# A change to a kernel

A Trainium2 kernel in Tile. Each change is traced through the code before it is run; then its result is given, and at the end why.

## The inputs

The reference program's inputs, by name, type and shape:

~~~text
L0_attn_x: float32 [4, 512, 256]
L0_attn_norm1_w: float32 [256]
L0_attn_wq: float32 [256, 128]
L0_attn_wk: float32 [256, 128]
L0_attn_wv: float32 [256, 256]
L0_attn_w_ig: float32 [256, 8]
L0_attn_b_ig: float32 [8]
L0_attn_w_fg: float32 [256, 8]
L0_attn_b_fg: float32 [8]
L0_attn_w_og: float32 [256, 256]
L0_attn_mh_w: float32 [256]
L0_attn_w_out: float32 [256, 256]
L0_attn_norm2_w: float32 [256]
L0_attn_w_gate: float32 [256, 1024]
L0_attn_w_up: float32 [256, 1024]
L0_attn_w_down: float32 [1024, 256]
L0_ffn_Wg: float32 [704, 256]
L0_ffn_Wu: float32 [704, 256]
L0_ffn_Wd: float32 [256, 704]
L0_ffn_Wr: float32 [8, 256]
L0_ffn_Ag: float32 [8, 16, 256]
L0_ffn_Bg: float32 [8, 704, 16]
L0_ffn_Au: float32 [8, 16, 256]
L0_ffn_Bu: float32 [8, 704, 16]
L0_ffn_Ad: float32 [8, 16, 704]
L0_ffn_Bd: float32 [8, 256, 16]
L1_attn_weight_qkv: float32 [768, 256]
L1_attn_weight_out: float32 [256, 256]
L1_ffn_w_gate: float32 [256, 1024]
L1_ffn_w_up: float32 [256, 1024]
L1_ffn_w_down: float32 [1024, 256]
~~~

## The kernel

This version passes the check below. Parts that the changes do not touch are left out, as marked.

~~~python
from contextlib import ExitStack
import concourse.bass as bass
import concourse.tile as tile
from concourse import mybir
from concourse.masks import make_identity
from concourse._compat import with_exitstack
F32 = mybir.dt.float32
AF = mybir.ActivationFunctionType
ALU = mybir.AluOpType
AX = mybir.AxisListType
P = 128
B, S, D = 4, 512, 256
NJ = S // P
KD = D // P
H, DQK, DV = 8, 16, 32
FF, NF = 1024, 1024 // P
DFF = 704
FCH = [(c * P, min(P, DFF - c * P)) for c in range((DFF + P - 1) // P)]
NFC = len(FCH)
E, R, K_TOP = 8, 16, 2
CAP = 15.0
LORA_SCALE = 2.0
AH, ADH = 16, 16
LOWEST = -3.0e38
FAR = 3.0e4
@with_exitstack
def layers_kernel(ctx: ExitStack, tc: tile.TileContext, io: dict, out: bass.AP):
    nc = tc.nc
    x_d = io["x"]
    const = ctx.enter_context(tc.tile_pool(name="const", bufs=1))
    wts = ctx.enter_context(tc.tile_pool(name="wts", bufs=1))
    xres = ctx.enter_context(tc.tile_pool(name="xres", bufs=1))
    dram = ctx.enter_context(tc.tile_pool(name="dram", bufs=2, space=bass.MemoryType.DRAM))
    psum = ctx.enter_context(tc.tile_pool(name="psum", bufs=1, space=bass.MemoryType.PSUM))
    count = [0]
    def new(pool, shape, tag, bufs=None, dtype=F32):
        count[0] += 1
        kw = {} if bufs is None else {"bufs": bufs}
        return pool.tile(shape, dtype, tag=tag, name=f"{tag}_{count[0]}", **kw)
    def mm_ps(name):
        count[0] += 1
        return psum.tile([P, 512], F32, tag="mm", bufs=7, name=f"{name}_{count[0]}")
    def acc_ps():
        return new(psum, [P, 512], "acc", 1)
    class InOrder:
        def __init__(self, engine):
            self.engine = engine
        def __getattr__(self, name):
            f = getattr(self.engine, name)
            def run(*args, **kw):
                return tc.keep_in_program_order(f(*args, **kw))
            return run
    pe, dve, act, pool = (InOrder(e) for e in (nc.tensor, nc.vector, nc.scalar, nc.gpsimd))
    class Flow:
        def __init__(self):
            self.now, self.streams = 0.0, []
        def add(self, gen, wait=0.0):
            self.streams.append([self.now + wait, gen])
        def step(self, s):
            wait = next(s[1], None)
            if wait is None:
                self.streams.remove(s)
            else:
                s[0] = self.now + wait
        def catch_up(self):
            while True:
                due = [s for s in self.streams if s[0] <= self.now]
                if not due:
                    return
                self.step(min(due, key=lambda s: s[0]))
        def until(self, done):
            while not done():
                s = min(self.streams, key=lambda s: s[0])
                self.now = max(self.now, s[0])
                self.step(s)
    flow = Flow()
    def mm(out, lhsT, rhs, start, stop, at_once=1):
        n = 1
        for m in out.shape[1:]:
            n *= m
        flow.now += 2 * max(0.107, n * 0.00084) / at_once
        pe.matmul(out, lhsT, rhs, start=start, stop=stop)
    def transpose(out, in_, eye):
        flow.now += 0.11
        pe.transpose(out, in_, eye)
    def load(t, src):
        nc.sync.dma_start(out=t, in_=src)
        return t
    def weight(name, n, tag=None, width=None):
        d = io[name]
        kk = d.shape[0] // P
        t = new(wts, [P, width or kk * n], tag or name)[:, 0 : kk * n].rearrange(
            "p (k n) -> p k n", n=n)
        return load(t, d.rearrange("(k p) n -> p k n", p=P))
    def column(name):
        t = new(const, [P, KD], name)
        return load(t, io[name].rearrange("(k p) -> p k", p=P))
    x_sb = []
    def load_x(j):
        t = new(xres, [P, B, D], f"x{j}")
        x_sb.append(load(t, x_d[:, j * P : (j + 1) * P, :].rearrange("b p d -> p b d")))
    load_x(0)
    norm1_c = column("norm1_w")
# ... lines 104 to 117 left out
    wguT = new(wts, [P, 2, KD, DFF], "wguT")
    for n, name in enumerate(("WgT", "WuT")):
        load(wguT[:, n, :, :], io[name].rearrange("(k p) n -> p k n", p=P))
    lora = new(wts, [P, 2 * DFF + NFC * E * R], "lora")
# ... lines 122 to 135 left out
    w_down = weight("w_down", D)
    for j in range(2, NJ):
        load_x(j)
    ident = new(const, [P, P], "ident")
    make_identity(nc, ident)
    ones = new(const, [B * H, P], "ones")
    nc.gpsimd.memset(ones, 1.0)
    mhalf = new(const, [P, B * H], "mhalf")
    nc.gpsimd.memset(mhalf, -0.5)
    parity = new(const, [P, 2], "parity")
    nc.vector.tensor_reduce(
        parity, ident.rearrange("p (a b c) -> p b a c", a=4, b=2, c=16), AX.XY, ALU.add
    )
    nc.vector.tensor_scalar_mul(parity, parity, DQK**-0.5)
    before = new(const, [P, E, E], "before")
    nc.gpsimd.memset(before, 1.0)
    nc.gpsimd.affine_select(
        out=before, in_=before, pattern=[[1, E], [-1, E]], compare_op=ALU.is_gt,
        fill=0.0, base=0, channel_multiplier=0,
    )
    late = new(const, [P, P], "late")
    nc.gpsimd.memset(late, 0.0)
    nc.gpsimd.affine_select(
        out=late, in_=late, pattern=[[1, P]], compare_op=ALU.is_ge, fill=FAR, base=0,
        channel_multiplier=-1)
    own_head = new(const, [P, H, DV + 1], "own_head")
    nc.gpsimd.memset(own_head, 1.0)
    for base, step in ((0, -DQK), (DQK - 1, DQK)):
        nc.gpsimd.affine_select(
            out=own_head, in_=own_head, pattern=[[step, H], [0, DV + 1]], compare_op=ALU.is_ge,
            fill=0.0, base=base, channel_multiplier=1 if step < 0 else -1)
    def inv_sqrt(o, i):
        n = i.shape[1]
        pool.tensor_tensor(out=o, in0=i, in1=mhalf[:, 0:n], op=ALU.pow)
    def layernorm(pool, x, xn):
        stats = new(pool, [P, NJ, 6], "stats", 2)
        mv = new(pool, [P, NJ, 2], "mv", 2)
        rstd = new(pool, [P, NJ], "rstd", 2)
        for j in range(NJ):
            dve.bn_stats(stats[:, j, :], x[:, j, :])
            dve.bn_aggr(mv[:, j, :], stats[:, j, :])
        dve.tensor_scalar(rstd, mv[:, :, 1], 1e-5, None, ALU.add)
        inv_sqrt(rstd, rstd)
        for j in range(NJ):
            dve.tensor_scalar(
                xn[:, j, :], x[:, j, :], mv[:, j, 0:1], rstd[:, j : j + 1], ALU.subtract, ALU.mult
            )
        return mv, rstd
    def transposed(src, dst, k, scale=None):
        pt = mm_ps("pt")
        for i in range(B):
            transpose(pt[:, i * P : (i + 1) * P], src(i, k), ident)
        if scale is None:
            act.copy(dst[:, k, :], pt)
        else:
            act.mul(dst[:, k, :], pt, scale[:, k : k + 1])
    def project(ps, w, xT, lo, n):
        for k in range(KD):
            mm(ps[0:n, :], w[:, k, lo : lo + n], xT[:, k, :], start=(k == 0), stop=(k == KD - 1))
    with ExitStack() as l0:
        wk0 = l0.enter_context(tc.tile_pool(name="l0", bufs=1))
        sm = l0.enter_context(tc.tile_pool(name="l0s", bufs=1))
        HB = H * B
        W = H * (DV + 1)
        def tmp():
            return new(wk0, [P, 512], "tmp", 7)
        def cols_of(i):
            return slice(i * P, (i + 1) * P)
        def by_head(t):
            return t.rearrange("p (h d) -> p h d", h=H)
        carry = {}
        state = [new(wk0, [P, H, DV + 1], f"state{b}") for b in range(B)]
        xns, rrs, xnTs, h2Ts, routes = {}, {}, {}, {}, {}
        attended, routed, mixed, added, passed = set(), set(), set(), set(), {-1}
        def front(j):
            xn = new(wk0, [P, B, D], "xn", 2)
            mv, rstd = layernorm(sm, x_sb[j], xn)
            rr = new(sm, [P, B], "rr", 2)
            dve.tensor_tensor(rr, rstd, rstd, ALU.mult)
            dve.tensor_tensor(rr, rr, mv[:, :, 1], ALU.mult)
            dve.tensor_scalar(rr, rr, 1e-6, None, ALU.add)
            inv_sqrt(rr, rr)
            yield 6
            xnT = new(wk0, [P, KD, S], "xnT", 2)
            for k in range(KD):
                transposed(lambda i, k: xn[:, i, k * P : (k + 1) * P], xnT, k)
                yield 0
            xns[j], rrs[j], xnTs[j] = xn, rr, xnT
            yield 3
            lg = mm_ps("lg")
            for b in range(B):
                for k in range(KD):
                    mm(lg[:, b * E : (b + 1) * E], xnT[:, k, cols_of(b)], wrT[:, k, :],
                       start=(k == 0), stop=(k == KD - 1))
            yield 1
            pr = new(sm, [P, B, E], "pr")
            dve.tensor_copy(pr, lg[:, 0 : B * E].rearrange("p (b e) -> p b e", e=E))
            st = new(sm, [P, B], "pst")
            dve.tensor_reduce(st, pr, AX.X, ALU.max)
            dve.tensor_tensor(pr, pr, st.unsqueeze(2).to_broadcast([P, B, E]), ALU.subtract)
            act.activation(pr, pr, AF.Exp)
            yield 3
            dve.tensor_reduce(st, pr, AX.X, ALU.add)
            dve.reciprocal(st, st)
            dve.tensor_tensor(pr, pr, st.unsqueeze(2).to_broadcast([P, B, E]), ALU.mult)
            own = pr.unsqueeze(3).to_broadcast([P, B, E, E])
            other = pr.unsqueeze(2).to_broadcast([P, B, E, E])
            gt, eq = (tmp()[:, 0 : B * E * E].rearrange("p (b e f) -> p b e f", e=E, f=E)
                      for _ in range(2))
            dve.tensor_tensor(gt, other, own, ALU.is_gt)
            dve.tensor_tensor(eq, other, own, ALU.is_equal)
            dve.tensor_tensor(
                eq, eq, before.unsqueeze(1).to_broadcast([P, B, E, E]), ALU.mult)
            dve.tensor_tensor(gt, gt, eq, ALU.add)
            rank = new(sm, [P, B, E], "rank")
            dve.tensor_reduce(rank, gt, AX.X, ALU.add)
            routes[j] = pr, rank
            routed.add(j)
        def mlstm(j):
            xn, rr, xb = xns[j], rrs[j], x_sb[j]
            first, last = j == 0, j == NJ - 1
            hin = new(wk0, [P, B, D], "normed")
            for i in range(B):
                act.mul(hin[:, i, :], xn[:, i, :], rr[:, i : i + 1])
            yield 2.5
            hinT = new(wk0, [P, KD, S], "featT", 2)
            for k in range(KD):
                transposed(lambda i, k: hin[:, i, k * P : (k + 1) * P], hinT, k, norm1_c)
                yield 0
            yield 2.5
            va = new(wk0, [P, B, H, DV + 1], "va")
            pool.memset(va[:, :, :, DV : DV + 1], 1.0)
            gz = new(sm, [P, B, 2 * H], "gz")
            for b in range(B):
                vp = mm_ps("vp")
                for k in range(KD):
                    mm(vp[:, 0 : D + 2 * H], hinT[:, k, cols_of(b)], wvg[:, k, :],
                       start=(k == 0), stop=(k == KD - 1))
                dve.tensor_tensor(gz[:, b, :], vp[:, D : D + 2 * H], gate_b, ALU.add)
                act.copy(va[:, b, :, 0:DV], by_head(vp[:, 0:D]))
                yield 0
            act.activation(gz, gz, AF.Tanh, scale=1.0 / CAP)
            fa = new(sm, [P, B, H], "fa")
            act.activation(fa, gz[:, :, H : 2 * H], AF.Abs, scale=CAP)
            fu = new(sm, [P, B, H], "fu")
            act.activation(fu, fa, AF.Exp, scale=-1.0)
            q_ps = mm_ps("q_ps")
            project(q_ps, wq, hinT, 0, P)
            qm = new(wk0, [P, 2, S], "qm")
            for s in range(2):
                dve.tensor_scalar_mul(qm[:, s, :], q_ps, parity[:, s : s + 1])
            while j - 1 not in passed:
                yield 0.5
            if not first:
                qs = new(wk0, [P, S], "qs")
                act.mul(qs, q_ps, DQK**-0.5)
            yield 0
            k_ps = mm_ps("k_ps")
            project(k_ps, wk, hinT, 0, P)
            kT = new(wk0, [P, S], "kT")
            act.copy(kT, k_ps)
            yield 1
            lg = new(sm, [P, 2, H, B], "lg")
            lf = lg[:, 0, :, :].rearrange("p h b -> p b h")
            dve.tensor_scalar_mul(
                lg[:, 1, :, :].rearrange("p h b -> p b h"), gz[:, :, 0:H], CAP)
            fz = new(sm, [P, B, H], "fz")
            dve.tensor_scalar(fz, fu, 2.0, None, ALU.add)
            dve.reciprocal(fz, fz)
            dve.tensor_tensor(fz, fz, fu, ALU.mult)
            fz2 = new(sm, [P, B, H], "fz2")
            dve.tensor_tensor(fz2, fz, fz, ALU.mult)
            fp = new(sm, [P, B, H], "fp")
            dve.tensor_scalar_mul(fp, fz2, 1.0 / 17.0)
            for n in range(15, 1, -2):
# ... lines 311 to 314 left out
            yield 0.8
            hr = new(wk0, [P, B, H, DV + 1], "hr")
            if not first:
                for b in range(B):
                    h_ps = mm_ps("h_ps")
                    mm(h_ps[:, 0:W], qs[:, cols_of(b)], state[b].rearrange("p h d -> p (h d)"),
                       start=True, stop=True)
                    act.copy(hr[:, b, :, :], by_head(h_ps[:, 0:W]))
            yield 1.5
            r_ps = mm_ps("r_ps")
            for n in range(2):
                transpose(
                    r_ps[0:HB, n * P : (n + 1) * P], lg[:, n, :, :].rearrange("p h b -> p (h b)"),
                    ident)
            f_row = new(sm, [HB, P], "f_row", 2)
            dve.tensor_tensor_scan(
                f_row, ones[:, 0:1].to_broadcast([HB, P]), r_ps[0:HB, 0:P],
                0.0 if first else carry["F"], ALU.mult, ALU.add)
            g_row = new(sm, [HB, P], "g_row")
            dve.tensor_tensor(g_row, r_ps[0:HB, P : 2 * P], f_row, ALU.subtract)
            m_row = new(sm, [HB, P], "m_row", 2)
            dve.tensor_tensor_scan(
                m_row, g_row, g_row, LOWEST if first else carry["M"], ALU.max, ALU.max)
            fm_row = new(sm, [HB, P], "fm_row")
            dve.tensor_tensor(fm_row, f_row, m_row, ALU.add)
            carry["F"], carry["M"] = f_row[:, P - 1 : P], m_row[:, P - 1 : P]
            if not last:
                m_end = new(sm, [HB, HB], "m_end")
                dve.tensor_scalar_mul(m_end, ident[0:HB, 0:HB], carry["M"])
            m_dram = new(dram, [HB, P], "m_dram")
            nc.sync.dma_start(out=m_dram, in_=m_row)
            by_parity = m_dram.rearrange("(r s b) t -> s r (b t)", s=2, b=B)
            ct = []
            for s in range(2):
                t = new(wk0, [P, H // 2, S], "ct", 2)
                nc.sync.dma_start(out=t, in_=by_parity[s].partition_broadcast(P))
                ct.append(t)
            yield 3
            t_ps = mm_ps("t_ps")
# ... lines 354 to 375 left out
                dve.tensor_tensor(dec[:, sub_n, :, :], carry["all"], m_all, ALU.subtract)
# ... lines 377 to 379 left out
            def spread_dec(n, b):
                return dec[:, n, :, b : b + 1].to_broadcast([P, H, DV + 1])
# ... lines 382 to 503 left out
                yp = mm_ps("yp")
# ... lines 505 to 531 left out
            h2Ts[j] = h2T
        def add_down(xb, bp, terms):
            yp = mm_ps("yp")
            for i in range(2):
                for n, (a, lo, w) in enumerate(terms):
                    mm(yp[:, i * D : (i + 1) * D], a[:, lo + i * P : lo + (i + 1) * P], w,
                       start=(n == 0), stop=(n == len(terms) - 1))
                    if n % 4 == 3:
                        yield 0
            xv = xb[:, bp : bp + 2, :].rearrange("p b d -> p (b d)")
            dve.tensor_tensor(xv, yp, xv, ALU.add)
        def mlp(j):
            h2T, xb = h2Ts[j], x_sb[j]
            aT = []
            for f in range(NF):
                gp, up = mm_ps("gp"), mm_ps("up")
                project(gp, w_gate, h2T, f * P, P)
                sl = tmp()
                act.activation(sl, gp, AF.Silu)
                yield
                project(up, w_up, h2T, f * P, P)
                aT.append(new(wk0, [P, S], "hid", 10))
                dve.tensor_tensor(aT[f], up, sl, ALU.mult)
                yield
            def down():
                for bp in range(0, B, 2):
                    yield from add_down(
                        xb, bp, [(aT[f], bp * P, w_down[:, f, :]) for f in range(NF)])
                added.add(j)
            flow.add(down(), 2.0)
        def experts(j):
            T = S // 2
            xnT, xb = xnTs[j], x_sb[j]
            pr, rank = routes[j]
            def spread(src):
                t = tmp().rearrange("p (b e r) -> p b e r", e=E, r=R)
                pool.tensor_copy(t, src.unsqueeze(3).to_broadcast([P, B, E, R]))
                yield
                ps = mm_ps("spread")
                for b in range(B):
                    transpose(
                        ps[:, cols_of(b)], t[:, b, :, :].rearrange("p e r -> p (e r)"), ident)
                return ps
            def base_of(half, c):
                f0, n = FCH[c]
                ps = mm_ps("base_ps")
                for m in range(2):
                    for k in range(KD):
                        mm(ps[0:n, m * T : (m + 1) * T], wguT[:, m, k, f0 : f0 + n],
                           xnT[:, k, half * T : (half + 1) * T], start=(k == 0),
                           stop=(k == KD - 1))
                base = new(wk0, [P, 2, T], "base", 2)
                act.copy(base[0:n, :, :], ps[0:n, :].rearrange("p (m t) -> p m t", m=2))
                return base
            low = []
            for n, w in enumerate((agT, auT)):
                lp = mm_ps("lp")
                project(lp, w, xnT, 0, P)
                t = tmp()
                act.mul(t, lp, LORA_SCALE)
                low.append(t)
                yield
            rank_ps = yield from spread(rank)
            rankT = new(wk0, [P, S], "rankT")
            act.copy(rankT, rank_ps)
            bases = [base_of(0, 0)]
            yield
            w_ps = yield from spread(pr)
            wT = new(wk0, [P, S], "wT")
            act.mul(wT, w_ps, LORA_SCALE)
            for n in range(2):
                own = new(wk0, [P, K_TOP, S], f"low{n}")
                for s in range(K_TOP):
                    dve.scalar_tensor_tensor(
                        own[:, s, :], rankT, float(s), low[n], ALU.is_equal, ALU.mult)
                low[n] = own
            def slots(t):
                return t.rearrange("p (s n) -> p s n", s=K_TOP)
            order = [(half, c) for half in range(2) for c in range(NFC)]
            ended = set()
            def project_down(dps, c, he):
                n = FCH[c][1]
                mm(dps, adT[0:n, c, :], he[0:n, :], start=(c == 0), stop=(c == NFC - 1))
            def finish(half, dps, pending, hb):
                here = slice(half * T, (half + 1) * T)
# ... lines 617 to 625 left out
                dve.tensor_tensor(t, dps, t, ALU.mult)
                dw = new(wk0, [P, T], "dw", 1)
                dve.tensor_tensor(dw, slots(t)[:, 0, :], slots(t)[:, 1, :], ALU.add)
                ended.add(half)
                yield 2
                terms = [(hb[c // 2][0:n, c % 2, :], 0, wdT[0:n, c, :])
                         for c, (_, n) in enumerate(FCH)]
                yield from add_down(xb, 2 * half, [*terms, (dw, 0, bdT)])
                if half == 1:
                    mixed.add(j)
            for i, (half, c) in enumerate(order):
                here = slice(half * T, (half + 1) * T)
                f0, n = FCH[c]
                if c == 0:
                    hb, pending = [], []
                base = bases.pop(0)
                if i + 1 < len(order):
                    bases.append(base_of(*order[i + 1]))
                    yield
                both = []
                for m, w in enumerate((bgT, buT)):
                    ps = mm_ps("delta")
                    mm(slots(ps)[0:n, :, :], w[:, f0 : f0 + n], low[m][:, :, here],
                       start=True, stop=True)
                    t = tmp()
                    dve.tensor_tensor(
                        slots(t)[0:n, :, :], slots(ps)[0:n, :, :],
                        base[0:n, m : m + 1, :].to_broadcast([n, K_TOP, T]), ALU.add)
                    both.append(t)
                    if m == 0:
                        act.activation(t[0:n, :], t[0:n, :], AF.Silu)
                    yield
                sl = new(wk0, [P, T], "sl", 2)
                act.activation(sl[0:n, :], base[0:n, 0, :], AF.Silu)
                if c % 2 == 0:
                    hb.append(new(wk0, [P, 2, T], "hid", 10))
                pool.tensor_tensor(
                    out=hb[c // 2][0:n, c % 2, :], in0=sl[0:n, :], in1=base[0:n, 1, :], op=ALU.mult)
                g, u = both
                pool.tensor_tensor(out=u[0:n, :], in0=u[0:n, :], in1=g[0:n, :], op=ALU.mult)
                pending.append((c, u))
                if len(pending) > 2:
                    if c == 2:
                        flow.until(lambda: half == 0 or 0 in ended)
                        dps = acc_ps()
                    project_down(dps, *pending.pop(0))
                    yield
                if c == NFC - 1:
                    flow.add(finish(half, dps, pending, hb))
                    yield
        def main():
            for j in range(NJ):
                flow.until(lambda: j in routed and (j == 0 or j - 1 in mixed))
                if j + 1 < NJ:
                    flow.add(following(j + 1))
                yield from experts(j)
                if j > 0:
                    flow.until(lambda: j - 1 in attended)
                    yield from mlp(j - 1)
            flow.until(lambda: NJ - 1 in attended)
            yield from mlp(NJ - 1)
        def following(j):
            yield 30
            while j >= 2 and j - 2 not in attended:
                yield 0.5
            yield from front(j)
        def attention_of_all():
            for j in range(NJ):
                while j not in xnTs or (j >= 2 and j - 2 not in added):
                    yield 0.5
                yield from mlstm(j)
                attended.add(j)
        flow.add(front(0))
        flow.add(attention_of_all())
        for _ in main():
            flow.catch_up()
        flow.until(lambda: not flow.streams)
    pe, dve, act, pool = nc.tensor, nc.vector, nc.scalar, nc.gpsimd
    qkvT = weight("qkvT", 3 * D, "WdT")
    f_gate = weight("f_gate", FF, "wguT", 4 * DFF)
    f_up = weight("f_up", FF, "lora", 2 * DFF + NFC * E * R)
    f_down = weight("f_down", D, "w_gate")
    aoT = weight("aoT", D, "w_out")
    with ExitStack() as l1:
        wk1 = l1.enter_context(tc.tile_pool(name="l1", bufs=2))
        sm = l1.enter_context(tc.tile_pool(name="l1s", bufs=2))
        def tmp1(tag, bufs):
            return new(wk1, [P, 512], tag, bufs)
        def attention(xT):
            q = new(wk1, [P, B, D], "q", 1)
            k = new(wk1, [P, B, D], "k", 1)
            v = new(wk1, [P, B, D], "v", 1)
            for l in range(B):
                qk_ps, v_ps = mm_ps("qk_ps"), mm_ps("v_ps")
                for ps, lo, n in ((qk_ps, 0, 2 * D), (v_ps, 2 * D, D)):
                    for kk in range(KD):
                        mm(ps[:, 0:n], xT[:, kk, l * P : (l + 1) * P], qkvT[:, kk, lo : lo + n],
                           start=(kk == 0), stop=(kk == KD - 1))
                nc.scalar.mul(q[:, l, :], qk_ps[:, 0:D], ADH**-0.5)
                nc.scalar.copy(k[:, l, :], qk_ps[:, D : 2 * D])
                nc.vector.tensor_copy(v[:, l, :], v_ps[:, 0:D])
            sc = new(sm, [P, B, B, AH], "sc")
            nc.gpsimd.memset(sc, LOWEST)
            for l in range(B):
                pd = new(wk1, [P, B, D], "pd")
                m = l + 1
                nc.gpsimd.tensor_tensor(
                    out=pd[:, 0:m, :], in0=k[:, 0:m, :],
                    in1=q[:, l : l + 1, :].to_broadcast([P, m, D]), op=ALU.mult)
                nc.vector.tensor_reduce(
                    sc[:, l, 0:m, :], pd[:, 0:m, :].rearrange("p m (h d) -> p m h d", d=ADH),
                    AX.X, ALU.add)
            st = new(sm, [P, B, AH], "st")
            by_m = sc.rearrange("p l m h -> p l h m")
            nc.vector.tensor_reduce(st, by_m, AX.X, ALU.max)
            stb = st.unsqueeze(2).to_broadcast([P, B, B, AH])
            nc.vector.tensor_tensor(sc, sc, stb, ALU.subtract)
            nc.scalar.activation(sc, sc, AF.Exp)
            nc.vector.tensor_reduce(st, by_m, AX.X, ALU.add)
            nc.vector.reciprocal(st, st)
            nc.vector.tensor_tensor(sc, sc, stb, ALU.mult)
            o = new(wk1, [P, B, D], "o", 1)
            for l in range(B):
                m = l + 1
                pd = new(wk1, [P, B, D], "pd")
                nc.gpsimd.tensor_tensor(
                    out=pd[:, 0:m, :].rearrange("p m (h d) -> p (m h) d", d=ADH),
                    in0=v[:, 0:m, :].rearrange("p m (h d) -> p (m h) d", d=ADH),
                    in1=sc[:, l, 0:m, :].rearrange("p m h -> p (m h)").unsqueeze(2).to_broadcast(
                        [P, m * AH, ADH]),
                    op=ALU.mult)
                nc.vector.tensor_reduce(
                    o[:, l, :], pd[:, 0:m, :].rearrange("p m c -> p c m"), AX.X, ALU.add)
            return o
        def sparsified(hs, aT, f0):
            a = []
            for t in hs:
                m = tmp1("abs", 5)
                nc.scalar.activation(m, t, AF.Abs)
                a.append(m)
            def flag(i, j, op=ALU.is_ge):
                t = tmp1("flag", 8)
                nc.vector.tensor_tensor(t, a[i], a[j], op)
                return t
            def total(x, y):
                t = tmp1("sum", 4)
                nc.gpsimd.tensor_tensor(out=t, in0=x, in1=y, op=ALU.add)
                return t
            c01, c02, d30 = flag(0, 1), flag(0, 2), flag(3, 0, ALU.is_gt)
            c12, c13, c23 = flag(1, 2), flag(1, 3), flag(2, 3)
            t0, t1, t2, t3 = total(c01, c02), total(c12, c13), total(c02, c12), total(c13, c23)
            nc.vector.scalar_tensor_tensor(t0, t0, -1.0, d30, ALU.add, ALU.is_ge)
            nc.vector.scalar_tensor_tensor(t1, t1, -1.0, c01, ALU.add, ALU.is_ge)
            nc.vector.tensor_tensor(t2, t2, c23, ALU.is_le)
            nc.vector.tensor_tensor(t3, t3, d30, ALU.is_le)
            for n, (keep, t) in enumerate(zip((t0, t1, t2, t3), hs)):
                nc.gpsimd.tensor_tensor(out=aT[:, f0 + n, :], in0=keep, in1=t, op=ALU.mult)
        for j in range(NJ):
            xt = x_sb[j]
            xn = new(wk1, [P, B, D], "xn", 1)
            layernorm(sm, xt, xn)
            xT = new(wk1, [P, KD, S], "xT")
            for k in range(KD):
                transposed(lambda l, k: xn[:, l, k * P : (k + 1) * P], xT, k)
            o = attention(xT)
            aT = new(wk1, [P, NF, S], "aT", 1)
            for f0 in range(0, NF, 4):
                hs = []
                for f in range(f0, f0 + 4):
                    gp, up = mm_ps("gp"), mm_ps("up")
                    project(gp, f_gate, xT, f * P, P)
                    project(up, f_up, xT, f * P, P)
                    t = tmp1("h", 6)
                    nc.scalar.activation(t, gp, AF.Silu)
                    nc.vector.tensor_tensor(t, up, t, ALU.mult)
                    hs.append(t)
                sparsified(hs, aT, f0)
            oT = new(wk1, [P, KD, S], "oT", 1)
            for k in range(KD):
                transposed(lambda l, k: o[:, l, k * P : (k + 1) * P], oT, k)
            terms = [(oT[:, k, :], aoT[:, k, :]) for k in range(KD)]
            terms += [(aT[:, f, :], f_down[:, f, :]) for f in range(NF)]
            for lp in range(0, B, 2):
                yp = mm_ps("yp")
                for l in (lp, lp + 1):
                    for n, (a, w) in enumerate(terms):
                        mm(yp[:, (l - lp) * D : (l - lp + 1) * D], a[:, l * P : (l + 1) * P], w,
                           start=(n == 0), stop=(n == len(terms) - 1))
                xv = xt[:, lp : lp + 2, :].rearrange("p l d -> p (l d)")
                nc.vector.tensor_tensor(xv, yp, xv, ALU.add)
            nc.sync.dma_start(
                out=out[:, j * P : (j + 1) * P, :].rearrange("l p d -> p l d"), in_=xt)
def kernel(**inputs):
    import numpy as np
    import concourse.bacc as bacc
    from concourse.bass_utils import run_bass_kernel_spmd
    a = {k: np.asarray(v) for k, v in inputs.items()}
    att, ffn = "L0_attn_", "L0_ffn_"
    laid = {"x": a[att + "x"]}
    for n in ("norm1_w", "wq", "wk", "wv", "w_ig", "b_ig", "w_fg", "b_fg", "w_og", "mh_w",
              "w_out", "norm2_w", "w_gate", "w_up", "w_down"):
        laid[n] = a[att + n]
    for n in ("Wg", "Wu", "Wd", "Wr"):
        laid[n + "T"] = a[ffn + n].T
    for n in ("Ag", "Au", "Ad"):
        laid[n + "T"] = a[ffn + n].reshape(E * R, -1).T
    for n in ("Bg", "Bu", "Bd"):
        laid[n + "T"] = a[ffn + n].transpose(0, 2, 1).reshape(E * R, -1)
    laid["qkvT"] = a["L1_attn_weight_qkv"].T
    laid["aoT"] = a["L1_attn_weight_out"].T
    for n in ("gate", "up"):
        w = a["L1_ffn_w_" + n].reshape(D, FF // 512, P, 4)
        laid["f_" + n] = w.transpose(0, 1, 3, 2).reshape(D, FF)
    w = a["L1_ffn_w_down"].reshape(FF // 512, P, 4, D)
    laid["f_down"] = w.transpose(0, 2, 1, 3).reshape(FF, D)
    nc = bacc.Bacc("TRN2", target_bir_lowering=False, num_devices=1)
    arrays, io = {}, {}
    for n, v in laid.items():
        v = np.ascontiguousarray(v)
        arrays[f"in_{n}"] = v
        io[n] = nc.dram_tensor(f"in_{n}", v.shape, mybir.dt.from_np(v.dtype), kind="ExternalInput").ap()
    out = nc.dram_tensor("out_0", (B, S, D), F32, kind="ExternalOutput").ap()
    with tile.TileContext(nc) as tc:
        layers_kernel(tc, io, out)
    r = run_bass_kernel_spmd(nc, [arrays], core_ids=[0])
    return r.results[0]["out_0"]
~~~

## The check

Each version is built for the chip and then run in the instruction-level simulator with its race detector on. The run must end, and the outputs must be finite and agree with the reference within bounds. A version can fail by a data race, a semaphore race, a deadlock, NaN or inf, wrong values, a read of memory that it has not written, or a refusal by the build. The simulator fills memory that was never written with NaN and refuses most reads of bytes that still belong to an earlier tile. Tile gives a tile its slot at its first write; tiles of one tag take their slots in the order in which the code first writes them, while other ready work may be reordered; a deadlock over slots is found when the kernel is built.

## Change 1, to the kernel above

~~~diff
--- before.py
+++ after.py
@@ -192,6 +192,18 @@
     def project(ps, w, xT, lo, n):
         for k in range(KD):
             mm(ps[0:n, :], w[:, k, lo : lo + n], xT[:, k, :], start=(k == 0), stop=(k == KD - 1))
+    both = ctx.enter_context(tc.tile_pool(name="both", bufs=2))
+    xTs = {}
+    def front_rows(j):
+        xn = new(both, [P, B, D], "xn")
+        layernorm(both, x_sb[j], xn)
+        yield 6
+        xT = new(both, [P, KD, S], "xnT")
+        for k in range(KD):
+            transposed(lambda l, k: xn[:, l, k * P : (k + 1) * P], xT, k)
+            yield 0
+        yield 2
+        xTs[j] = xT
     with ExitStack() as l0:
         wk0 = l0.enter_context(tc.tile_pool(name="l0", bufs=1))
         sm = l0.enter_context(tc.tile_pool(name="l0s", bufs=1))
@@ -208,15 +220,15 @@
         xns, rrs, xnTs, h2Ts, routes = {}, {}, {}, {}, {}
         attended, routed, mixed, added, passed = set(), set(), set(), set(), {-1}
         def front(j):
-            xn = new(wk0, [P, B, D], "xn", 2)
-            mv, rstd = layernorm(sm, x_sb[j], xn)
+            xn = new(both, [P, B, D], "xn")
+            mv, rstd = layernorm(both, x_sb[j], xn)
             rr = new(sm, [P, B], "rr", 2)
             dve.tensor_tensor(rr, rstd, rstd, ALU.mult)
             dve.tensor_tensor(rr, rr, mv[:, :, 1], ALU.mult)
             dve.tensor_scalar(rr, rr, 1e-6, None, ALU.add)
             inv_sqrt(rr, rr)
             yield 6
-            xnT = new(wk0, [P, KD, S], "xnT", 2)
+            xnT = new(both, [P, KD, S], "xnT")
             for k in range(KD):
                 transposed(lambda i, k: xn[:, i, k * P : (k + 1) * P], xnT, k)
                 yield 0
@@ -683,6 +695,7 @@
                     flow.until(lambda: j - 1 in attended)
                     yield from mlp(j - 1)
             flow.until(lambda: NJ - 1 in attended)
+            flow.add(front_rows(0))
             yield from mlp(NJ - 1)
         def following(j):
             yield 30
@@ -700,121 +713,154 @@
         for _ in main():
             flow.catch_up()
         flow.until(lambda: not flow.streams)
-    pe, dve, act, pool = nc.tensor, nc.vector, nc.scalar, nc.gpsimd
     qkvT = weight("qkvT", 3 * D, "WdT")
     f_gate = weight("f_gate", FF, "wguT", 4 * DFF)
     f_up = weight("f_up", FF, "lora", 2 * DFF + NFC * E * R)
     f_down = weight("f_down", D, "w_gate")
     aoT = weight("aoT", D, "w_out")
     with ExitStack() as l1:
-        wk1 = l1.enter_context(tc.tile_pool(name="l1", bufs=2))
-        sm = l1.enter_context(tc.tile_pool(name="l1s", bufs=2))
-        def tmp1(tag, bufs):
-            return new(wk1, [P, 512], tag, bufs)
-        def attention(xT):
-            q = new(wk1, [P, B, D], "q", 1)
-            k = new(wk1, [P, B, D], "k", 1)
-            v = new(wk1, [P, B, D], "v", 1)
+        wk1 = l1.enter_context(tc.tile_pool(name="l1", bufs=1))
+        sm = l1.enter_context(tc.tile_pool(name="l1s", bufs=1))
+        outs, halves = {}, {}
+        def attend_rows(j, q, k, v):
+            sc = new(sm, [P, B, B, AH], "sc", 2)
+            pool.memset(sc, LOWEST)
+            for l in range(B):
+                m = l + 1
+                pd = new(wk1, [P, B, D], "pd", 2)
+                pool.tensor_tensor(
+                    out=pd[:, 0:m, :], in0=k[:, 0:m, :],
+                    in1=q[:, l : l + 1, :].to_broadcast([P, m, D]), op=ALU.mult)
+                yield 0.7 * m
+                dve.tensor_reduce(
+                    sc[:, l, 0:m, :], pd[:, 0:m, :].rearrange("p m (h d) -> p m h d", d=ADH),
+                    AX.X, ALU.add)
+                yield 0.3
+            yield 1
+            st = new(sm, [P, B, AH], "st", 2)
+            by_m = sc.rearrange("p l m h -> p l h m")
+            dve.tensor_reduce(st, by_m, AX.X, ALU.max)
+            stb = st.unsqueeze(2).to_broadcast([P, B, B, AH])
+            dve.tensor_tensor(sc, sc, stb, ALU.subtract)
+            act.activation(sc, sc, AF.Exp)
+            yield 4
+            dve.tensor_reduce(st, by_m, AX.X, ALU.add)
+            dve.reciprocal(st, st)
+            dve.tensor_tensor(sc, sc, stb, ALU.mult)
+            yield 2
+            o = new(wk1, [P, B, D], "o", 1)
+            for l in range(B):
+                m = l + 1
+                pd = new(wk1, [P, B, D], "pd", 2)
+                pool.tensor_tensor(
+                    out=pd[:, 0:m, :].rearrange("p m (h d) -> p (m h) d", d=ADH),
+                    in0=v[:, 0:m, :].rearrange("p m (h d) -> p (m h) d", d=ADH),
+                    in1=sc[:, l, 0:m, :].rearrange("p m h -> p (m h)").unsqueeze(2).to_broadcast(
+                        [P, m * AH, ADH]),
+                    op=ALU.mult)
+                yield 0.7 * m
+                dve.tensor_reduce(
+                    o[:, l, :], pd[:, 0:m, :].rearrange("p m c -> p c m"), AX.X, ALU.add)
+                yield 0.3
+            outs[j] = o
+        def sparsified(j, hs, hm, aT):
+            BF = mybir.dt.bfloat16
+            def flags(n, tag, bufs=2):
+                return new(wk1, [P, n, S], tag, bufs, BF)
+            yield 1.5
+            c0123 = flags(2, "c0123")
+            dve.tensor_tensor(c0123, hm[:, 0:4:2, :], hm[:, 1:4:2, :], ALU.is_ge)
+            yield 0.5
+            c0213 = flags(2, "c0213")
+            dve.tensor_tensor(c0213, hm[:, 0:2, :], hm[:, 2:4, :], ALU.is_ge)
+            yield 0.5
+            rest = flags(2, "rest")
+            c12, d30 = rest[:, 0, :], rest[:, 1, :]
+            dve.tensor_tensor(c12, hm[:, 1, :], hm[:, 2, :], ALU.is_ge)
+            dve.tensor_tensor(d30, hm[:, 3, :], hm[:, 0, :], ALU.is_gt)
+            yield 0.5
+            t03, t21 = flags(2, "t03", 1), flags(2, "t21", 1)
+            dve.tensor_tensor(t03, c0123, c0213, ALU.add)
+            dve.tensor_tensor(
+                t21, c0213, rest[:, 0:1, :].to_broadcast([P, 2, S]), ALU.add)
+            yield 0.5
+            keep = new(wk1, [P, 4, S], "keep", 2, BF)
+            for n, (t, other, op) in enumerate((
+                    (t03[:, 0, :], d30, ALU.is_gt), (t21[:, 1, :], c0123[:, 0, :], ALU.is_gt),
+                    (t21[:, 0, :], c0123[:, 1, :], ALU.is_le), (t03[:, 1, :], d30, ALU.is_le))):
+                dve.tensor_tensor(keep[:, n, :], t, other, op)
+            yield 0.5
+            for n in range(0, 4, 2):
+                dve.tensor_tensor(
+                    aT[:, n : n + 2, :], keep[:, n : n + 2, :], hs[:, n : n + 2, :], ALU.mult)
+                yield 0.5
+            halves.setdefault(j, []).append(aT)
+        def finish_rows(j):
+            xt = x_sb[j]
+            while j not in outs:
+                yield 0.5
+            yield 1
+            o = outs[j]
+            oT = new(wk1, [P, KD, S], "oT", 1)
+            for k in range(KD):
+                transposed(lambda l, k: o[:, l, k * P : (k + 1) * P], oT, k)
+                yield 0
+            while len(halves.get(j, ())) < 2:
+                yield 0.5
+            yield 1
+            terms = [(oT[:, k, :], aoT[:, k, :]) for k in range(KD)]
+            terms += [(a[:, n, :], f_down[:, 4 * i + n, :])
+                      for i, a in enumerate(halves[j]) for n in range(4)]
+            for lp in range(0, B, 2):
+                yp = mm_ps("yp")
+                for l in (lp, lp + 1):
+                    for n, (a, w) in enumerate(terms):
+                        mm(yp[:, (l - lp) * D : (l - lp + 1) * D], a[:, l * P : (l + 1) * P], w,
+                           start=(n == 0), stop=(n == len(terms) - 1))
+                        if n % 5 == 4:
+                            yield 0.8
+                xv = xt[:, lp : lp + 2, :].rearrange("p l d -> p (l d)")
+                dve.tensor_tensor(xv, yp, xv, ALU.add)
+            nc.sync.dma_start(
+                out=out[:, j * P : (j + 1) * P, :].rearrange("l p d -> p l d"), in_=xt)
+        def rows(j):
+            xT = xTs[j]
+            q, k, v = (new(wk1, [P, B, D], n, 1) for n in "qkv")
             for l in range(B):
                 qk_ps, v_ps = mm_ps("qk_ps"), mm_ps("v_ps")
                 for ps, lo, n in ((qk_ps, 0, 2 * D), (v_ps, 2 * D, D)):
                     for kk in range(KD):
                         mm(ps[:, 0:n], xT[:, kk, l * P : (l + 1) * P], qkvT[:, kk, lo : lo + n],
                            start=(kk == 0), stop=(kk == KD - 1))
-                nc.scalar.mul(q[:, l, :], qk_ps[:, 0:D], ADH**-0.5)
-                nc.scalar.copy(k[:, l, :], qk_ps[:, D : 2 * D])
-                nc.vector.tensor_copy(v[:, l, :], v_ps[:, 0:D])
-            sc = new(sm, [P, B, B, AH], "sc")
-            nc.gpsimd.memset(sc, LOWEST)
-            for l in range(B):
-                pd = new(wk1, [P, B, D], "pd")
-                m = l + 1
-                nc.gpsimd.tensor_tensor(
-                    out=pd[:, 0:m, :], in0=k[:, 0:m, :],
-                    in1=q[:, l : l + 1, :].to_broadcast([P, m, D]), op=ALU.mult)
-                nc.vector.tensor_reduce(
-                    sc[:, l, 0:m, :], pd[:, 0:m, :].rearrange("p m (h d) -> p m h d", d=ADH),
-                    AX.X, ALU.add)
-            st = new(sm, [P, B, AH], "st")
-            by_m = sc.rearrange("p l m h -> p l h m")
-            nc.vector.tensor_reduce(st, by_m, AX.X, ALU.max)
-            stb = st.unsqueeze(2).to_broadcast([P, B, B, AH])
-            nc.vector.tensor_tensor(sc, sc, stb, ALU.subtract)
-            nc.scalar.activation(sc, sc, AF.Exp)
-            nc.vector.tensor_reduce(st, by_m, AX.X, ALU.add)
-            nc.vector.reciprocal(st, st)
-            nc.vector.tensor_tensor(sc, sc, stb, ALU.mult)
-            o = new(wk1, [P, B, D], "o", 1)
-            for l in range(B):
-                m = l + 1
-                pd = new(wk1, [P, B, D], "pd")
-                nc.gpsimd.tensor_tensor(
-                    out=pd[:, 0:m, :].rearrange("p m (h d) -> p (m h) d", d=ADH),
-                    in0=v[:, 0:m, :].rearrange("p m (h d) -> p (m h) d", d=ADH),
-                    in1=sc[:, l, 0:m, :].rearrange("p m h -> p (m h)").unsqueeze(2).to_broadcast(
-                        [P, m * AH, ADH]),
-                    op=ALU.mult)
-                nc.vector.tensor_reduce(
-                    o[:, l, :], pd[:, 0:m, :].rearrange("p m c -> p c m"), AX.X, ALU.add)
-            return o
-        def sparsified(hs, aT, f0):
-            a = []
-            for t in hs:
-                m = tmp1("abs", 5)
-                nc.scalar.activation(m, t, AF.Abs)
-                a.append(m)
-            def flag(i, j, op=ALU.is_ge):
-                t = tmp1("flag", 8)
-                nc.vector.tensor_tensor(t, a[i], a[j], op)
-                return t
-            def total(x, y):
-                t = tmp1("sum", 4)
-                nc.gpsimd.tensor_tensor(out=t, in0=x, in1=y, op=ALU.add)
-                return t
-            c01, c02, d30 = flag(0, 1), flag(0, 2), flag(3, 0, ALU.is_gt)
-            c12, c13, c23 = flag(1, 2), flag(1, 3), flag(2, 3)
-            t0, t1, t2, t3 = total(c01, c02), total(c12, c13), total(c02, c12), total(c13, c23)
-            nc.vector.scalar_tensor_tensor(t0, t0, -1.0, d30, ALU.add, ALU.is_ge)
-            nc.vector.scalar_tensor_tensor(t1, t1, -1.0, c01, ALU.add, ALU.is_ge)
-            nc.vector.tensor_tensor(t2, t2, c23, ALU.is_le)
-            nc.vector.tensor_tensor(t3, t3, d30, ALU.is_le)
-            for n, (keep, t) in enumerate(zip((t0, t1, t2, t3), hs)):
-                nc.gpsimd.tensor_tensor(out=aT[:, f0 + n, :], in0=keep, in1=t, op=ALU.mult)
-        for j in range(NJ):
-            xt = x_sb[j]
-            xn = new(wk1, [P, B, D], "xn", 1)
-            layernorm(sm, xt, xn)
-            xT = new(wk1, [P, KD, S], "xT")
-            for k in range(KD):
-                transposed(lambda l, k: xn[:, l, k * P : (k + 1) * P], xT, k)
-            o = attention(xT)
-            aT = new(wk1, [P, NF, S], "aT", 1)
+                    yield
+                act.mul(q[:, l, :], qk_ps[:, 0:D], ADH**-0.5)
+                act.copy(k[:, l, :], qk_ps[:, D : 2 * D])
+                act.copy(v[:, l, :], v_ps[:, 0:D])
+            flow.add(attend_rows(j, q, k, v), 1)
+            if j + 1 < NJ:
+                flow.add(front_rows(j + 1), 10)
             for f0 in range(0, NF, 4):
-                hs = []
-                for f in range(f0, f0 + 4):
+                hs = new(wk1, [P, 4, S], "hs", 2)
+                hm = new(wk1, [P, 4, S], "hm", 2)
+                aT = new(wk1, [P, 4, S], "aT", 3)
+                for n in range(4):
                     gp, up = mm_ps("gp"), mm_ps("up")
-                    project(gp, f_gate, xT, f * P, P)
-                    project(up, f_up, xT, f * P, P)
-                    t = tmp1("h", 6)
-                    nc.scalar.activation(t, gp, AF.Silu)
-                    nc.vector.tensor_tensor(t, up, t, ALU.mult)
-                    hs.append(t)
-                sparsified(hs, aT, f0)
-            oT = new(wk1, [P, KD, S], "oT", 1)
-            for k in range(KD):
-                transposed(lambda l, k: o[:, l, k * P : (k + 1) * P], oT, k)
-            terms = [(oT[:, k, :], aoT[:, k, :]) for k in range(KD)]
-            terms += [(aT[:, f, :], f_down[:, f, :]) for f in range(NF)]
-            for lp in range(0, B, 2):
-                yp = mm_ps("yp")
-                for l in (lp, lp + 1):
-                    for n, (a, w) in enumerate(terms):
-                        mm(yp[:, (l - lp) * D : (l - lp + 1) * D], a[:, l * P : (l + 1) * P], w,
-                           start=(n == 0), stop=(n == len(terms) - 1))
-                xv = xt[:, lp : lp + 2, :].rearrange("p l d -> p (l d)")
-                nc.vector.tensor_tensor(xv, yp, xv, ALU.add)
-            nc.sync.dma_start(
-                out=out[:, j * P : (j + 1) * P, :].rearrange("l p d -> p l d"), in_=xt)
+                    project(gp, f_gate, xT, (f0 + n) * P, P)
+                    act.activation(hs[:, n, :], gp, AF.Silu)
+                    yield
+                    project(up, f_up, xT, (f0 + n) * P, P)
+                    dve.tensor_tensor(hs[:, n, :], up, hs[:, n, :], ALU.mult)
+                    act.activation(hm[:, n, :], hs[:, n, :], AF.Abs)
+                    yield
+                flow.add(sparsified(j, hs, hm, aT))
+            flow.add(finish_rows(j))
+        def all_rows():
+            for j in range(NJ):
+                flow.until(lambda: j in xTs)
+                yield from rows(j)
+        for _ in all_rows():
+            flow.catch_up()
+        flow.until(lambda: not flow.streams)
 def kernel(**inputs):
     import numpy as np
     import concourse.bacc as bacc
~~~

### Trace

1. The hunks, in order.
 - Hunk 1: a persistent pool `both` (bufs=2), the dict `xTs`, and the generator `front_rows`, with tags `xn`, `xnT`, `stats`, `mv`, `rstd`.
 - Hunk 2: `front` takes `xn`, `xnT` and the norm statistics from `both`.
 - Hunk 3: `flow.add(front_rows(0))` before the last `mlp`.
 - Hunk 4: the line that restored the plain engines goes, so layer 1 runs under `InOrder`. Layer 1 becomes streams: `attend_rows` (`sc` 2, `st` 2, `pd` 2, `o` 1), `sparsified` (bf16 flags, `keep`, `aT` 3), `finish_rows` (`oT` 1, PSUM `mm`), and main `rows` (`q`, `k`, `v` 1 each, `hs` 2, `hm` 2).

2. Names. `experts` assigns `both = []`, which is local to `experts`; `front` is a sibling function and sees the pool. `layernorm` has a parameter `pool`, but `inv_sqrt` uses the outer one. Both close.

3. Does `front_rows(0)` read finished rows? `x_sb[0]` last changes in `add_down` for rows 0, emitted far before the last `mlp`. Tile orders the read behind the write. Its `xnT` is the fifth tile of two slots and needs the third, that of `front(2)`, whose readers, in `front(2)` itself and `experts(2)`, are already emitted. Closed.

4. Is the new keep logic the same? `hm[:, 0:4:2]` against `hm[:, 1:4:2]` gives c01, c23; `hm[:, 0:2]` against `hm[:, 2:4]` gives c02, c13. So `t03` = (c01+c02, c23+c13) and `t21` = (c02+c12, c13+c12). The old `t0 - 1 >= d30` equals `t0 > d30` on integers, and the four pairings match the old ones. The values 0, 1 and 2 are exact in bf16. Closed on values.

5. `aT` has three slots. The fourth tile, the second half of rows 1, needs the first, read in `finish_rows(0)`. That depends on the emission times, so those are worked out next for the one-slot tags too.

6. Costs per main step: one `l` of qkv is 2 x 0.86 + 2 x 0.43 = 2.58; one `project` of 512 columns is 1.72. `rows` yields 4 times in qkv and 16 times in the FFN. Layer 0 drained every stream, so rows 0 starts clean; call that time 0. After qkv, 10.32; `attend_rows(0)` is due at 11.32, `front_rows(1)` at 20.32.

7. `attend_rows(0)` by FFN step k, a stream being resumed only in `catch_up`:
 - k=1 (12.04): first-loop product l=0; k=2 its reduce; k=3 l=1; k=4 reduce; k=5 l=2 (wait 2.1, so k=7 reduce); k=8 l=3 (wait 2.8).
 - k=10 (27.52): reduce l=3, and `front_rows(1)` adds its eight transposes (0.88), so `yield 1` also passes there.
 - k=11 (30.12): max, subtract, Exp, `yield 4` to 34.12.
 - k=14 (35.28): sum, reciprocal, multiply, `yield 2` to 37.28.
 - k=16 (38.72): `o` and the second-loop product l=0, the first reader of `v`.
 So when rows 0 ends, three of the four second-loop reads of `v` are not yet emitted.

8. Rows 1 begins at once, since `flow.until(lambda: j in xTs)` already holds. Catch-ups, with `finish_rows(0)` idle on `outs` and so adding no PE time:
 - 41.30: reduce l=0. Then Activation gets `act.copy(v[:, l, :], ...)` for rows 1, l=0: the first write of the new `v`.
 - 43.88: product l=1. 46.46: reduce l=1. 49.04: product l=2, next due 51.14.
 - `attend_rows(1)` is added, due 50.04.
 - 50.76 (first gate project and `Silu` emitted): `attend_rows(1)` emits its memset and its product l=0, taking a `pd`. Old reduce l=2 is not due.
 - Before the next catch-up main emits `dve.tensor_tensor(hs[:, n, :], up, hs[:, n, :], ALU.mult)`.
 - 52.48: old reduce l=2, then reduce l=0 of rows 1.
 - 54.20: old product l=3, the last reader of the old `v`.

9. Can the new `v` get its slot? `v` has one buffer, so the copy on Activation waits for the release of the old `v`, that is for old product l=3 on Pool. This alone is only a wait, provided that Pool can reach that product without Activation.

10. What does old product l=3 need? It writes a `pd`, a tag with two slots. The order of first writes is l=1, l=2, rows-1 l=0, l=3. The two live tiles are then l=2 and rows-1 l=0, so one of their reduces must run first. Both reduces stand on Vector after the `hs` multiply of rows 1.

11. Can that multiply run? It reads `hs`, written by `act.activation(hs[:, n, :], gp, AF.Silu)`, which stands on Activation after the four `v` copies of rows 1. `InOrder` wraps every call in `tc.keep_in_program_order`, and the line that would have restored the plain engines is gone, so the scheduler may not lift the reduce over the multiply or the Silu over the copy. Even at the queues, the Trainium skill's PSUM page gives Scalar and Vector as strict FIFO.

12. The ring: `v` copy (Activation) waits for old product l=3 (Pool), which waits for a `pd`, so for old reduce l=2 (Vector), behind the `hs` multiply, which needs the Silu (Activation), behind the `v` copy. Could the margin move it? At 50.76 the reduce misses its 51.14 by 0.38. The start time cancels out and no left-out line adds to the count in layer 1, so the ordering is fixed when the code is traced.

13. The remaining places. `q` and `k` of rows 0 are last read in the first loop, emitted at k=8, so their one slot closes. For `aT`, `finish_rows(0)` is itself held behind `outs[0]` but lies past the ring. For space, layer 1 tiles come to about 108 KiB plus 16 KiB now lasting in `both`; weights partly left out keep the total from being formed, so a refusal for space cannot be excluded. Operands of the new Pool calls are all SBUF tiles; `v` is evacuated from PSUM by Activation, which is legal.

14. Weighing. The value logic and names hold. The ring over `v` and `pd` follows from printed waits and costs, on every schedule that keeps program order, and is found when the kernel is built. The residual doubts are the exact working of `keep_in_program_order` and the space total. The forecast is a deadlock over slots in layer 1, between rows 0 and rows 1.

Verdict before the run: it deadlocks (chance of passing: 10 in 100).

### Result

The version passed the check. It also gave the right result on a Trainium2 chip.

## Why change 1 passed

A near version deadlocked:

~~~text
DeadlockException: Deadlock detected!
Tile hm_1011_3813 (needed by I-3823, InstActivation from kernel.py::51) is waiting for a slot of tag 'hm' of pool 'l1' (bufs=1); all of that tag's slots are held by hm_991_3743.
Tile up_1030_3880 (needed by I-3885, InstMatmult from kernel.py::51) is waiting for a slot of tag 'mm' of pool 'psum' (bufs=7); all of that tag's slots are held by gp_1019_3840, gp_1024_3858, gp_1029_3879, pt_1016_3825, pt_1018_3834, up_1020_3841, up_1025_3859.
If the tiles on a line above must be live at the same time, raise bufs= for their tag or give some of them another tag.
  line 894, in kernel: with tile.TileContext(nc) as tc:
~~~

From that version to this one:

~~~diff
--- before.py
+++ after.py
@@ -766,6 +766,6 @@
         def sparsified(j, hs, hm, aT):
             BF = mybir.dt.bfloat16
-            def flags(n, tag):
-                return new(wk1, [P, n, S], tag, 2, BF)
+            def flags(n, tag, bufs=2):
+                return new(wk1, [P, n, S], tag, bufs, BF)
             yield 1.5
             c0123 = flags(2, "c0123")
@@ -780,5 +780,5 @@
             dve.tensor_tensor(d30, hm[:, 3, :], hm[:, 0, :], ALU.is_gt)
             yield 0.5
-            t03, t21 = flags(2, "t03"), flags(2, "t21")
+            t03, t21 = flags(2, "t03", 1), flags(2, "t21", 1)
             dve.tensor_tensor(t03, c0123, c0213, ALU.add)
             dve.tensor_tensor(
@@ -842,5 +842,5 @@
             for f0 in range(0, NF, 4):
                 hs = new(wk1, [P, 4, S], "hs", 2)
-                hm = new(wk1, [P, 4, S], "hm", 1)
+                hm = new(wk1, [P, 4, S], "hm", 2)
                 aT = new(wk1, [P, 4, S], "aT", 3)
                 for n in range(4):
~~~

The easiest place to break is `hm`. `sparsified` is a stream and opens with `yield 1.5`. In rows 0 it starts at 25.80 and is due at 27.30. Before the catch-up at 27.52, `rows` has already emitted `act.activation(hm[:, n, :], hs[:, n, :], AF.Abs)` for the second group.

The readers of the first `hm` follow on Vector: `c0123` at 27.52, `c0213` at 30.12, and `c12` and `d30` at 31.84. The last two stand after the second group's `hs` multiply for n=1. That multiply needs its Silu, which stands on Activation behind the Abs.

With one slot, the Abs waits for `d30`, `d30` for the multiply, the multiply for the Silu, and the Silu for the Abs. The message shows the first part: `hm_1011_3813`, needed by an Activation, waits while `hm_991_3743` holds the only slot. The Vector side is likely, since the message does not name it. The full `mm` tag follows from it: `pt_1016`, `pt_1018` and the `gp` tiles wait for Activation.

`hm = new(wk1, [P, 4, S], "hm", 2)` gives the second group its own slot. The third `hm`, in rows 1, needs the first, whose readers were all emitted in rows 0. The rule comes from the code (`keep_in_program_order`), from the check (a tile takes its slot at its first write) and from the message.

The trace in hindsight. Step 6 went wrong: "`rows` yields 4 times in qkv". The `yield` is indented with `for kk`, inside `for ps, lo, n in (...)`, so it runs eight times, after 1.72 and after 2.58 in each `l`. The indentation was assumed, not checked.

Step 8 then falls. From 38.72 the catch-ups come at 40.44, 41.30, 43.02, 43.88, 45.60, 46.46, 48.18 and 49.04. Reduce l=2 is emitted at 46.46 and product l=3 at 48.18, both before rows 1's `attend_rows` (due 50.04) and its first `hs` multiply. The ring of steps 9 to 12 has no such link: the `v` copy only waits. The second fault hinted at, space, is absent too, since the build passed.

Step 1 lists the slots of `hs` and `hm`, but no step checked them, and `hm` is where the near version broke. Step 7's times for rows 0 stand; the order of the numbers in the message (`pt_1016`, `pt_1018`, `gp_1019`) fits them.

To carry over. When engines keep program order and streams resume only at a main loop's yields, read each yield's indentation before counting. Then check, for every tag written by the main loop and read by a delayed stream, that the slots outlast the last reader's emission, or that no reader emitted later needs anything queued behind the waiting write, so that the write only waits.
